# A change to a kernel

A Trainium2 kernel in raw Bass. Each change is traced through the code before it is run; then its result is given, and at the end why.

## The inputs

The reference program's inputs, by name, type and shape:

~~~text
x: float32 [12500, 256]
src: int32 [200000]
dst: int32 [200000]
edge_weight1: float32 [200000, 1]
L0_gnn_Wq: float32 [256, 256]
L0_gnn_Wk: float32 [256, 256]
L0_gnn_Wv: float32 [256, 256]
L0_gnn_Wp: float32 [256, 256]
L0_gnn_bp: float32 [256]
L0_gnn_ln1_g: float32 [256]
L0_gnn_ln1_b: float32 [256]
L0_gnn_ln2_g: float32 [256]
L0_gnn_ln2_b: float32 [256]
L0_gnn_W1: float32 [256, 1024]
L0_gnn_b1: float32 [1024]
L0_gnn_W2: float32 [1024, 256]
L0_gnn_b2: float32 [256]
L1_gnn_W_lin: float32 [256, 256]
L1_gnn_b_lin: float32 [256]
L1_gnn_W_gat: float32 [256, 256]
L1_gnn_attn_l: float32 [8, 32]
L1_gnn_attn_r: float32 [8, 32]
L1_gnn_gat_bias: float32 [256]
~~~

## The kernel

This version passes the check below. Parts that the changes do not touch are left out, as marked.

~~~python
from contextlib import ExitStack
import concourse.bass as bass
from concourse import mybir
F32 = mybir.dt.float32
I32 = mybir.dt.int32
ALU = mybir.AluOpType
ACT = mybir.ActivationFunctionType
AXX = mybir.AxisListType.X
P = 128
N, D, H, E = 12500, 256, 8, 200000
HD = D // H
FFN = 4 * D
# ... lines 13 to 15 left out
SPAN = 2 * P
NSPAN = -(-E // SPAN)
ST = 8
CH = 2 * ST
RW = CH + 1
# ... lines 21 to 26 left out
BIG = 1.0e30
# ... lines 28 to 31 left out
class Chain:
    def __init__(self, eng, sem, per):
        self.eng, self.sem, self.per, self.k, self.n = eng, sem, per, 0, 0
    def start(self, n):
        self.k, self.n = 0, n
    def did(self, ins):
        ins.then_inc(self.sem, 1)
        self.k += 1
    def sync(self):
        self.eng.wait_ge(self.sem, self.n * self.per + self.k)
    def seq(self, ins):
        self.did(ins)
        self.sync()
    def end(self):
        assert self.k == self.per, (self.k, self.per)
class Blk:
    def __init__(self, n, layer):
        self.n, self.layer, self.c = n, layer, n + layer * NB
        self.par, self.quad, self.half = n % 2, n % 4, n // 2
        self.slot, self.glap = n % RING[layer], n // RING[layer]
        self.live = 0 <= n < NB
# ... lines 53 to 75 left out
def wait(eng, sem, count):
    if isinstance(count, int) and count <= 0:
        return
    eng.wait_ge(sem, count)
def build(nc, x, last, edges, Wq, Wk, Wv, Wp, bp, g1, b1n, g2, b2n, W1, b1, W2, b2,
          Wl, bl, Wg, al, ar, gb, out):
    ctx = ExitStack()
    with ctx:
        def sb(name, shape, dt=F32):
            return ctx.enter_context(nc.sbuf_tensor(name, shape, dt))
        def sem(name):
            return ctx.enter_context(nc.semaphore(name))
        def dram(name, shape):
            return nc.dram_tensor(name, shape, F32, kind="Internal").ap()
        kv_tab = dram("kv_tab", (NPAD, KVW))
        q_tab = dram("q_tab", (NPAD, D))
        h_tab = dram("h_tab", (NPAD, D))
        ft_tab = dram("ft_tab", (NPAD, FTW))
# ... lines 94 to 101 stand in the diff
        tile_of = sb("tile_of", [P, NS])
        same = sb("same", [P, NS])
        tile_row = sb("tile_row", [1, NS], I32)
        endstep = sb("endstep", [1, NT], I32)
        endf = sb("endf", [1, NT])
        last_i = sb("last_i", [P, LC], I32)
        last_t = sb("last_t", [P, LC], I32)
        last_f = sb("last_f", [P, LC])
        last_s = sb("last_s", [P, LC])
        mhalf = sb("mhalf", [P, 1])
        GW = max(RING[0] * CH * KVW, RING[1] * CH * FTW)
        Gf = sb("Gf", [P, GW])[:, :]
        rows = [[Gf[:, k * CH * w:(k + 1) * CH * w].rearrange("p (c w) -> p c w", c=CH) for k in range(n)]
                for n, w in ((RING[0], KVW), (RING[1], FTW))]
        ef = sb("ef", [P, NB, CH, 4], I32)
        qs = sb("qs", [P, ST, D])
        oh = sb("oh", [P, 4, CH, P])
        oht = sb("oht", [P, 2, 4, P])
        oh0 = sb("oh0", [P, 2, 2])
        prod = sb("prod", [P, 2, 2, D])
        absd = sb("absd", [P, 2, 4, P])
        ev = sb("ev", [P, 4, 2, HV])
        acc = sb("acc", [P, 2, ST, HV])
        accr = sb("accr", [P, HV])
# ... lines 126 to 146 stand in the diff
        used = [0]
        def carve(n):
            a = used[0]
            used[0] += n
            assert used[0] <= GW
            return Gf[:, a:a + n]
        st = sb("st", [P, 4, 6])
        mv = sb("mv", [P, 4, 2])
# ... lines 155 to 175 left out
        dloc, lk = [ef[:, :, :, k].bitcast(F32) for k in (1, 2)]
        ohf = oh[:, :, :, :].rearrange("p a c n -> p (a c n)")
        accf = acc[:, :, :, :].rearrange("p a s n -> p (a s n)")
        cmp_ = [(ohf if c < 4 else accf)[:, (c % 4) * NS:(c % 4 + 1) * NS] for c in range(LC)]
        cmpe = [ev[:, :, :, :].rearrange("p a k n -> p (a k n)")[:, c * NT:(c + 1) * NT] for c in range(LC)]
        S_ = {}
        for name in """const_made gather_free stats_made setup_loaded path_dve path_pe w_loaded
            q_x0 q_x1 q_x2 q_x3 q_dve q_rstd q_relu q_tr q_hT q_mm q_ka q_st0 q_st1 q_st2 q_st3 q_vq
            m_w m_wge m_acc m_h m_x m_dve0 m_dve1 m_dve2 m_dve3 m_var1 m_var2 m_var3 m_rs1 m_rs2 m_rs3
            m_tr0 m_tr1 m_tr2 m_tr3 m_cp0 m_cp1 m_cp2 m_cp3 m_mm0 m_mm1 m_mm2 m_mm3 m_w1 m_gelu
            m_sxh m_sft m_rdacc m_fo m_xb m_hb m_h1b f_in0 f_in1 f_in2 f_in3 f_dve f_st0 f_st1""".split():
# ... lines 187 to 201 stand in the diff
        block = ctx.enter_context(nc.Block())
        def hc(ap):
            return ap.rearrange("p (h c) -> p h c", h=H)
        def hv(ap):
            return ap.rearrange("p (h w) -> p h w", h=H)
        @block.sync
        def _(sp):
            sp.dma_start(last_i[:, :], last.rearrange("(p c) -> p c", c=LC)).then_inc(S_["setup_loaded"], 16)
            for w, src in ((w_v, Wv), (w_kq[:, :, 0:D], Wk), (w_kq[:, :, D:2 * D], Wq)):
                sp.dma_start(w, src.rearrange("(k p) n -> p k n", p=P)).then_inc(S_["w_loaded"], 16)
            def q_load(t, k):
                wait(sp, S_["q_dve"], QN * (t - 3))
# ... lines 214 to 240 left out
            def q_rows(layer, B, s, t):
                tab, w = (q_tab, D) if layer == 0 else (er_tab, H)
                wait(sp, E_["qexp"], (B.c - 1) * ST + s + 1)
# ... lines 244 to 250 left out
            def edge_phase(layer):
# ... lines 252 to 254 left out
                for b in range(NB):
                    B, ahead = Blk(b, layer), Blk(b + 2, layer)
                    for s in range(ST):
                        q_rows(layer, B, s, tile(B, s))
                        if layer == 0 and ahead.live:
                            edge_rows(ahead, s, tile(ahead, s))
                for par in range(2):
                    sp.wait_ge(acs[layer][par], 16 * ST * (NB // 2))
# ... lines 263 to 271 left out
            def m_turn(t):
                if not isinstance(t, int) or t < NT:
                    wait(sp, S_["m_rdacc"], t)
                    e = sp.value_load(endstep[0:1, bass.ds(t, 1)], min_val=0, max_val=NS - 1)
                    sp.dma_start(at_in, sums[bass.ds(e * P, P), :]).then_inc(S_["m_acc"], 16)
                    wait(sp, S_["m_hb"], t)
                    sp.dma_start(ht, h_tab[bass.ds(t * P, P), :]).then_inc(S_["m_h"], 16)
                if not isinstance(t, int) or 2 <= t <= NT + 1:
                    wait(sp, S_["m_xb"], t - 2)
# ... lines 281 to 293 left out
            def f_load(t, k):
                wait(sp, S_["f_dve"], FIN * (t - 3))
# ... lines 296 to 307 left out
                f_turn(t, t)
            with sp.Fori(1, (NT - 3) // 4) as i:
                for k in range(4):
                    f_turn(4 * i + k, k)
            for t in range((NT - 3) // 4 * 4, NT):
                f_turn(t, t % 4)
            for par in range(2):
                sp.wait_ge(S_[f"f_st{par}"], 16 * (NT // 2))
# ... lines 316 to 327 stand in the diff
                      allow_small_or_imprecise_dtypes=True).then_inc(cm, 1)
            pool.iota(spanid[:, :], [[1, LC]], base=0, channel_multiplier=LC,
                      allow_small_or_imprecise_dtypes=True).then_inc(cm, 1)
            def rstd(k, ready, n, done):
# ... lines 332 to 338 stand in the diff
                tab = (kv_tab, ft_tab)[layer]
                ring = RING[layer]
                def turn(B):
                    if not B.live:
                        return
                    if layer == 0:
                        pool.wait_ge(efl[B.quad], 16 * ST * (B.n // 4 + 1))
                    for c in range(CH):
                        if c % 2 == 0 and B.n >= ring:
                            pool.wait_ge(E_["ev_made"], (B.c - ring) * ST + c // 2 + 1)
# ... lines 349 to 359 left out
            def m_turn(t):
                if on(2, t):
                    pool.wait_ge(S_["m_dve1"], M1 * (t - 2) + M1)
                    wait(pool, S_["m_dve2"], M2 * (t - 3) + 1)
                    pool.tensor_tensor(h1b, h1, v_b2, ALU.add).then_inc(S_["m_h1b"], 1)
# ... lines 365 to 367 left out
                if on(2, t):
                    pool.wait_ge(S_["m_x"], 16 * (t - 1))
                    wait(pool, S_["m_dve2"], M2 * (t - 3) + 5)
                    pool.tensor_tensor(xb, xt, v_b2n, ALU.add).then_inc(S_["m_xb"], 1)
                if on(0, t):
                    pool.wait_ge(S_["m_h"], 16 * (t + 1))
                    wait(pool, S_["m_dve1"], M1 * (t - 1) + 1)
                    pool.tensor_tensor(hb, ht, v_bp, ALU.add).then_inc(S_["m_hb"], 1)
            m_turns(pool, m_turn)
            pool.wait_ge(S_["m_sxh"], 16 * NT)
            pool.wait_ge(S_["m_sft"], 32 * NT)
            edge_phase(1)
        @block.scalar
# ... lines 381 to 387 stand in the diff
                    act.wait_ge(S_["q_dve"], QN * (t + 1))
                    wait(act, S_[f"q_st{a}"], 48 * laps[0])
                    act.activation(hts[a], qns[a], ACT.Relu).then_inc(S_["q_relu"], 1)
                if not isinstance(t, int) or 1 <= t <= NT:
                    act.wait_ge(S_["q_tr"], t)
                    wait(act, S_["q_mm"], t - 4)
                    copy(hTs[b], bank[b % 2][:, 0:D], S_["q_hT"])
                if not isinstance(t, int) or t >= 2:
                    act.wait_ge(S_["q_mm"], t - 1)
                    wait(act, S_[f"q_st{c}"], 48 * laps[2])
                    copy(kvos[c][:, 0:D], bank[2 + c % 2][:, 0:D], S_["q_ka"])
                    act.activation(qos[c], bank[2 + c % 2][:, D:2 * D], ACT.Copy,
                                   scale=float(HD) ** -0.5).then_inc(S_["q_ka"], 1)
            tiles(act, q_turn)
            def distances(B, g):
                if B.layer == 0 and g == 0:
                    act.wait_ge(E_["dloc_made"], B.n + 1)
                for k in range(4):
                    act.activation(absd[:, g % 2, k, :], lane[:, :], ACT.Abs, scale=-1.0,
                                   bias=dloc[:, B.n, 4 * g + k:4 * g + k + 1]).then_inc(E_["ohd"], 1)
            def onehots(B, g):
                act.wait_ge(E_["ohd"], 16 * B.c + 4 * g + 4)
                act.activation(oh[:, B.quad, 4 * g:4 * g + 4, :].rearrange("p c n -> p (c n)"),
                               absd[:, g % 2, :, :].rearrange("p c n -> p (c n)"), ACT.Relu, scale=-1.0,
                               bias=ones[:, 0:1]).then_inc(E_["oh_made"], 1)
            def turned(B, g):
                act.wait_ge(E_["oht_tr"], B.c * 4 + g + 1)
                if g == 2:
                    act.wait_ge(E_["oh0_made"], 2 * B.c + 2)
                copy(oht[:, g % 2, :, :].rearrange("p c n -> p (c n)"), bank[g % 2][:, :], E_["oht_cp"])
            def first_node(B):
                act.wait_ge(E_["oht_cp"], B.c * 4 + 1)
                copy(oh0[:, B.par, 0:1], oht[:, 0, 0, 0:1], E_["oh0_made"])
# ... lines 421 to 429 stand in the diff
                     bank[7][0:1, 0:3 * P].rearrange("p (q h c) -> p q h c", q=3, c=CH), E_["rows_cp"])
            def entering(B):
                act.wait_ge(E_["row"], ROW * B.c + 2)
                copy(xy[0:1, 0, :].rearrange("p (h c) -> p h c", c=CH),
# ... lines 434 to 444 stand in the diff
            def sum_store(layer, B, s):
                act.wait_ge(E_["accd"], B.c * ST + s + 1)
                act.dma_start(sums[bass.ds((B.n * ST + s) * P, P), :],
                              acc[:, B.par, s, :]).then_inc(acs[layer][B.par], 16)
            def edge_phase(layer):
                def turn(B):
                    A = B.on(-1)
                    for s in range(ST):
# ... lines 453 to 461 stand in the diff
                            C, r = step_at(B, s + 4)
                            if C.live:
                                turned(C, r // 2)
                            C, r = step_at(B, s + 6)
                            if C.live:
                                distances(C, r // 2)
                        else:
                            C, r = step_at(B, s + 5)
                            if C.live:
                                onehots(C, r // 2)
                        C, r = step_at(B, s - 14)
                        if C.live:
                            sum_store(layer, C, r)
                        if s == 1 and A.live:
                            entering(A)
                        if s == 3 and A.live:
                            weights(A)
# ... lines 479 to 489 left out
            def m_turn(t):
                if on(2, t):
                    act.wait_ge(S_["m_tr1"], t - 1)
                    copy(h1T, bank[4][:, 0:D], S_["m_cp1"])
                if on(4, t):
                    u = t - 4
                    act.wait_ge(S_["m_mm3"], u + 1)
                    wait(act, S_["m_sft"], 32 * u)
                    copy(hv(fo[:, 0:HV])[:, :, 0:HD], hv(bank[7][:, 0:D]), S_["m_fo"])
                    copy(fo[:, HV:FTW], bank[7][:, D:D + H], S_["m_fo"])
                    copy(ero, bank[7][:, D + H:D + 2 * H], S_["m_fo"])
                if on(2, t):
                    u = t - 2
                    for f in range(FC):
                        if f % 4 == 0:
                            act.wait_ge(S_["m_w1"], 2 * u + f // 4 + 1)
                        act.activation(gT[:, f * P:(f + 1) * P], bank[2 + f // 4][:, (f % 4) * P:(f % 4 + 1) * P],
                                       ACT.Gelu, bias=v_b1[:, f:f + 1]).then_inc(S_["m_gelu"], 1)
                if on(0, t):
                    act.wait_ge(S_["m_tr0"], t + 1)
                    copy(atT, bank[4][:, 0:D], S_["m_cp0"])
                if on(3, t):
                    u = t - 3
                    act.wait_ge(S_["m_tr2"], u + 1)
                    act.activation(h2T, bank[5][:, 0:D], ACT.Relu).then_inc(S_["m_cp2"], 1)
                    act.wait_ge(S_["m_mm2"], u + 1)
                    for c in range(2):
                        act.activation(hlT[:, c * P:(c + 1) * P], bank[6][:, c * P:(c + 1) * P], ACT.Identity,
                                       bias=v_bl[:, c:c + 1]).then_inc(S_["m_cp3"], 1)
            m_turns(act, m_turn)
            edge_phase(1)
        @block.tensor
        def _(pe):
            def mm(o, a, r, first=True, end=True):
# ... lines 524 to 530 stand in the diff
                for k in range(2):
                    mm(bank[4 + k][:, 0:half], ones[:, :], cmp_[c][:, k * half:(k + 1) * half],
                       c == 0, c == LC - 1)
                m = mm(bank[6][:, 0:NT], ones[:, :], cmpe[c], c == 0, c == LC - 1)
            m.then_inc(S_["path_pe"], 1)
            pe.wait_ge(S_["w_loaded"], 48)
            def q_turn(t, slots, laps):
                _, b, c = slots
                if not isinstance(t, int) or 1 <= t <= NT:
                    pe.wait_ge(S_["q_relu"], t)
                    wait(pe, S_["q_hT"], t - 2)
                    tr(bank[b % 2][:, 0:P], hts[b][:, 0:P])
                    tr(bank[b % 2][:, P:D], hts[b][:, P:D]).then_inc(S_["q_tr"], 1)
                if not isinstance(t, int) or t >= 2:
                    pe.wait_ge(S_["q_hT"], t - 1)
                    wait(pe, S_["q_vq"], t - 3)
                    wait(pe, S_["q_ka"], 2 * (t - 3))
                    for k in range(2):
                        mm(bank[2 + c % 2][:, :], hTs[c][:, k * P:(k + 1) * P], w_kq[:, k, :], k == 0, k == 1)
                    for k in range(2):
                        m = mm(bank[4 + c % 2][:, 0:D], hTs[c][:, k * P:(k + 1) * P], w_v[:, k, :], k == 0, k == 1)
                    m.then_inc(S_["q_mm"], 1)
            tiles(pe, q_turn)
            def turns(B, g):
                pe.wait_ge(E_["oh_made"], B.c * 4 + g + 1)
                for k in range(4):
                    m = tr(bank[g % 2][:, k * P:(k + 1) * P], oh[:, B.quad, 4 * g + k, :])
                m.then_inc(E_["oht_tr"], 1)
            def spread(layer, B, s):
                if s % 2 == 0:
                    pe.wait_ge(E_["oht_cp"], B.c * 4 + s // 2 + 1)
                pe.wait_ge(qld[s], 16 * (B.c + 1))
                if layer == 0:
                    wait(pe, E_["prodd"], B.c * ST + s - 1)
                elif s == 0:
                    wait(pe, E_["smade"], B.c - 1)
                for k in range(2):
                    a = oht[:, (s // 2) % 2, 2 * (s % 2) + k, :]
                    if layer == 0:
                        m = mm(bank[2 + s % 2][:, k * D:(k + 1) * D], a, qs[:, s, :])
                    else:
                        c = 2 * s + k
                        m = mm(bank[2 + B.par][:, c * H:(c + 1) * H], a, qs[:, s, 0:H])
                m.then_inc(E_["qexp"], 1)
            def agg(B, s):
                pe.wait_ge(E_["ev_made"], B.c * ST + s + 1)
                o = bank[4 + s % 2][:, 0:HV]
                mm(o, oh[:, B.quad, 2 * s, :], ev[:, s % 4, 0, :], True, False)
# ... lines 579 to 603 stand in the diff
                    for s in range(ST):
                        if s == 0 and A.live:
                            scores_turned(A)
                        if s % 2 == 0:
                            C, r = step_at(B, s + 4)
                            if C.live:
                                turns(C, r // 2)
                        C, r = step_at(B, s + 2)
                        if C.live:
                            spread(layer, C, r)
                        C, r = step_at(B, s - 12)
                        if C.live:
                            agg(C, r)
                        if s == 0 and A.live:
                            row_values(A)
                        if s == 1 and A.live:
# ... lines 620 to 627 stand in the diff
                for g in range(2):
                    turns(z, g)
                for s in range(2):
                    spread(layer, z, s)
                for b in range(NB + 2):
                    turn(Blk(b, layer))
            edge_phase(0)
            pe.wait_ge(S_["m_w"], 16 * 15)
            pe.wait_ge(S_["m_wge"], 1)
            def m_turn(t):
                def turned(b, at_, src, done):
                    tr(bank[b][:, at_:at_ + P], src[:, 0:P])
                    tr(bank[b][:, at_ + P:at_ + D], src[:, P:D]).then_inc(done, 1)
                def product(o, a, w, done):
                    for c in range(2):
                        m = mm(o, a[:, c * P:(c + 1) * P], w[:, c, :], c == 0, c == 1)
# ... lines 644 to 647 left out
                if on(4, t):
# ... lines 649 to 651 left out
                    wait(pe, S_["m_fo"], 3 * u)
                    product(bank[7][:, 0:D + 2 * H], hlT, w_ge, S_["m_mm3"])
                if on(2, t):
                    u = t - 2
                    pe.wait_ge(S_["m_cp1"], u + 1)
                    for f in range(FC):
                        for c in range(2):
                            m = mm(bank[2 + f // 4][:, (f % 4) * P:(f % 4 + 1) * P],
# ... lines 660 to 665 left out
                if on(2, t):
                    wait(pe, S_["m_dve2"], M2 * (u - 1) + 1)
                    for f in range(FC):
                        pe.wait_ge(S_["m_gelu"], FC * u + f + 1)
                        m = mm(bank[1][:, 0:D], gT[:, f * P:(f + 1) * P], w_2[:, f, :], f == 0, f == FC - 1)
# ... lines 671 to 674 left out
                if on(0, t):
                    pe.wait_ge(S_["m_cp0"], t + 1)
                    wait(pe, S_["m_dve1"], M1 * (t - 1) + 1)
                    product(bank[0][:, 0:D], atT, w_p, S_["m_mm0"])
                if on(3, t):
                    pe.wait_ge(S_["m_cp2"], t - 2)
                    for k in range(2):
                        for c in range(2):
                            m = mm(bank[6][:, k * P:(k + 1) * P], w_l[:, c, k * P:(k + 1) * P],
                                   h2T[:, c * P:(c + 1) * P], c == 0, c == 1)
                    m.then_inc(S_["m_mm2"], 1)
            m_turns(pe, m_turn)
            edge_phase(1)
# ... lines 688 to 702 stand in the diff
            c0.seq(V.tensor_copy(last_f[:, :], last_t[:, :]))
            c0.seq(V.tensor_tensor(last_s[:, :], last_f[:, :], spanid[:, :], ALU.add))
            for c in range(LC):
                V.tensor_scalar(cmp_[c], steps[:, :], last_s[:, c:c + 1], None,
                                ALU.is_gt).then_inc(S_["path_pe"], 1)
                V.tensor_scalar(cmpe[c], steps[:, 0:NT], last_f[:, c:c + 1], None,
                                ALU.is_ge).then_inc(S_["path_pe"], 1)
            dve.wait_ge(S_["path_pe"], 2 * LC + 1)
            half = NS // 2
            for k in range(2):
                c0.seq(V.tensor_tensor(tile_of[:, k * half:(k + 1) * half], steps[:, k * half:(k + 1) * half],
                                       bank[4 + k][:, 0:half], ALU.subtract))
            c0.seq(V.memset(same[:, 0:1], 0.0))
            c0.seq(V.tensor_tensor(same[:, 1:NS], tile_of[:, 1:NS], tile_of[:, 0:NS - 1], ALU.is_equal))
            c0.seq(V.tensor_tensor(endf[:, :], bank[6][0:1, 0:NT], steps[0:1, 0:NT], ALU.add))
            c0.seq(V.tensor_copy(endstep[:, :], endf[:, :]))
            fresh(c0)
            V.tensor_copy(tile_row[:, :], tile_of[0:1, :]).then_inc(S_["path_dve"], 1)
            cq = Chain(dve, S_["q_dve"], QN)
            def q_turn(t, slots, laps):
                if not isinstance(t, int) or t < NT:
# ... lines 724 to 726 left out
                    wait(dve, S_["q_relu"], t - 3)
                    cq.seq(V.bn_stats(st[:, 0, :], xts[a]))
                    dve.sem_inc(S_["stats_made"], 1)
                    cq.seq(V.bn_aggr(mv[:, 0, :], st[:, 0, :]))
                    V.tensor_scalar(vr[:, 0:1], mv[:, 0, 1:2], EPS, None, ALU.add).then_inc(S_["q_rstd"], 1)
                    dve.wait_ge(S_["q_rstd"], 2 * t + 2)
                    cq.did(V.tensor_scalar(qns[a], xts[a], mv[:, 0, 0:1], vr[:, 1:2],
                                           ALU.subtract, ALU.mult))
                    cq.end()
                if not isinstance(t, int) or t >= 2:
                    dve.wait_ge(S_["q_mm"], t - 1)
                    c = slots[2]
                    wait(dve, S_[f"q_st{c}"], 48 * laps[2])
# ... lines 740 to 742 left out
            def places(B):
                dve.wait_ge(efl[B.quad], 16 * ST * (B.n // 4 + 1))
                dst = ef[:, B.n, :, 1]
                V.tensor_tensor(lk[:, B.n, :], dst, ef[:, B.n, :, 2], ALU.not_equal).then_inc(E_["lk_made"], 1)
                V.scalar_tensor_tensor(
                    dloc[:, B.n, :].rearrange("p (s k) -> p s k", k=2),
                    tile_of[:, B.n * ST:(B.n + 1) * ST].unsqueeze(2).to_broadcast([P, ST, 2]), -float(P),
                    dst.rearrange("p (s k) -> p s k", k=2), ALU.mult, ALU.add).then_inc(E_["dloc_made"], 1)
            def outside(B):
# ... lines 752 to 755 left out
                V.scalar_tensor_tensor(mt[:, 0, :], dloc[:, B.n, :], -float(P - 1), dloc[:, B.n, :],
                                       ALU.add, ALU.mult).then_inc(E_["mt_made"], 1)
            def mask(layer, B):
                dve.wait_ge(E_["mt_made"], B.c + 1)
                if layer == 0:
                    V.tensor_scalar(mt[:, 1, :], mt[:, 0, :], 0.0, -BIG, ALU.is_gt,
                                    ALU.mult).then_inc(E_["mt2_made"], 1)
                else:
                    V.tensor_scalar(bm[:, B.quad, :], mt[:, 0, :], 0.0, -BIG, ALU.is_gt,
                                    ALU.mult).then_inc(E_["bm_made"], 1)
            def bias(B):
# ... lines 767 to 777 stand in the diff
                dve.wait_ge(E_["qexp"], u + 1)
                V.tensor_tensor(prod[:, s % 2, :, :], rows[0][B.slot][:, 2 * s:2 * s + 2, 0:D],
                                bank[2 + s % 2][:, :].rearrange("p (k n) -> p k n", k=2),
                                ALU.mult).then_inc(E_["prodd"], 1)
            def reduce(B, s):
                dve.wait_ge(E_["prodd"], B.c * ST + s + 1)
                V.tensor_reduce(hc(sred[:, :])[:, :, 2 * s:2 * s + 2].rearrange("p h c -> p c h"),
                                prod[:, s % 2, :, :].rearrange("p k (h w) -> p k h w", h=H), AXX,
                                ALU.add).then_inc(E_["redd"], 1)
            def scores(layer, B):
                dve.wait_ge(E_["bm_made"], B.c + 1)
                if layer == 0:
                    dve.wait_ge(E_["redd"], B.c * ST + ST)
                else:
                    dve.wait_ge(E_["sadd"], 2 * B.n + 2)
                V.tensor_tensor(hc(S[:, :]), hc((sred, slk)[layer][:, :]),
                                bm[:, B.quad, :].unsqueeze(1).to_broadcast([P, H, CH]),
                                ALU.add).then_inc(E_["smade"], 1)
            def el_er(B):
                dve.wait_ge(gat[1][B.slot][0], 16 * CH * (B.glap + 1))
                dve.wait_ge(E_["qexp"], B.c * ST + ST)
                V.tensor_tensor(hc(sred[:, :]), rows[1][B.slot][:, :, HV:FTW].rearrange("p c h -> p h c"),
                                bank[2 + B.par][:, 0:P].rearrange("p (c h) -> p h c", h=H),
                                ALU.add).then_inc(E_["sadd"], 1)
            def leaky(B):
# ... lines 803 to 845 stand in the diff
                    dve.wait_ge(E_["accd"], B.c * ST)
                V.tensor_tensor(hv(accr[:, :]), hv(acc[:, 1 - B.par, ST - 1, :]),
                                rm[:, B.par, :].unsqueeze(2).to_broadcast([P, H, HD + 1]),
                                ALU.mult).then_inc(E_["resc"], 1)
            def weigh(layer, B, s):
                if s == 0:
                    dve.wait_ge(E_["ex_made"], B.c + 1)
                val = rows[0][B.slot][:, 2 * s:2 * s + 2, KVW - HV:KVW] if layer == 0 else \
                    rows[1][B.slot][:, 2 * s:2 * s + 2, 0:HV]
                V.tensor_tensor(ev[:, s % 4, :, :].rearrange("p k (h w) -> p k h w", h=H),
                                val.rearrange("p k (h w) -> p k h w", h=H),
                                hc(ex[:, B.par, :])[:, :, 2 * s:2 * s + 2].rearrange("p h k -> p k h")
                                .unsqueeze(3).to_broadcast([P, 2, H, HD + 1]),
                                ALU.mult).then_inc(E_["ev_made"], 1)
            def add(layer, B, s):
                dve.wait_ge(E_["agg"], B.c * ST + s + 1)
                if s:
                    prev = acc[:, B.par, s - 1, :]
                    dve.wait_ge(E_["accd"], B.c * ST + s)
                else:
                    prev = accr[:, :]
                    dve.wait_ge(E_["resc"], B.c + 1)
                    wait(dve, acs[layer][B.par], 16 * ST * B.half)
                V.scalar_tensor_tensor(acc[:, B.par, s, :], prev, same[:, B.n * ST + s:B.n * ST + s + 1], bank[4 + s % 2][:, 0:HV],
                                       ALU.mult, ALU.add).then_inc(E_["accd"], 1)
            def edge_phase(layer):
                def turn(B):
                    A, C = B.on(-1), B.on(2)
                    for s in range(ST):
                        V_, v = step_at(B, s - 12)
                        W_, w = step_at(B, s - 13)
                        if B.live:
                            if layer == 0:
# ... lines 879 to 884 stand in the diff
                            rescaled(A)
# ... lines 886 to 898 stand in the diff
                            elif s == 7:
                                leaky(B)
                        if s == 1 and A.live:
                            row_scans(A)
                        if C.live:
                            if s == 4 and layer == 0:
                                places(C)
# ... lines 906 to 909 left out
                            if s == 7 and layer == 0:
                                bias(C)
                        if W_.live:
                            add(layer, W_, w)
                        if s == 7 and B.live:
                            scores(layer, B)
                for b in range(2):
# ... lines 917 to 921 left out
                    if layer == 0:
                        bias(z)
# ... lines 924 to 927 left out
            c1 = Chain(dve, E_["init1"], 99)
            c1.start(0)
            c1.seq(V.memset(fo[:, 0:HV], 1.0))
            for c in range(2):
                for k, v in enumerate((v_al, v_ar)):
                    c1.seq(V.tensor_tensor(wtmp, w_ge[:, c, 0:D], v, ALU.mult))
                    c1.seq(V.tensor_reduce(w_ge[:, c, D + k * H:D + (k + 1) * H], hv(wtmp), AXX, ALU.add))
            dve.sem_inc(S_["m_wge"], 1)
            def stats(ch, k, src):
                ch.seq(V.bn_stats(st[:, k, :], src))
                dve.sem_inc(S_["stats_made"], 1)
                ch.seq(V.bn_aggr(mv[:, k, :], st[:, k, :]))
                V.tensor_scalar(vr[:, 2 * k:2 * k + 1], mv[:, k, 1:2], EPS, None, ALU.add).then_inc(S_[f"m_var{k}"], 1)
            def centre(ch, k, src, g, dst):
                ch.seq(V.scalar_tensor_tensor(dst, src, mv[:, k, 0:1], g, ALU.subtract, ALU.mult))
            def scale(ch, k, src, b, dst, n):
                dve.wait_ge(S_[f"m_rs{k}"], n + 1)
                ch.seq(V.scalar_tensor_tensor(dst, src, vr[:, 2 * k + 1:2 * k + 2], b, ALU.mult, ALU.add))
            def m_turn(t):
                if on(0, t):
                    ch = Chain(dve, S_["m_dve0"], M0)
                    ch.start(t)
                    dve.wait_ge(S_["m_acc"], 16 * (t + 1))
                    ch.seq(V.tensor_scalar(den[:, 0:H], hv(at_in)[:, :, HD], 1e-30, None, ALU.max))
                    ch.seq(V.reciprocal(den[:, H:2 * H], den[:, 0:H]))
                    wait(dve, S_["m_tr0"], t)
                    V.tensor_tensor(hv(at), hv(at_in)[:, :, 0:HD],
                                    den[:, H:2 * H].unsqueeze(2).to_broadcast([P, H, HD]),
                                    ALU.mult).then_inc(S_["m_rdacc"], 1)
                    ch.end()
                if on(3, t):
                    u = t - 3
                    ch = Chain(dve, S_["m_dve2"], M2)
                    ch.start(u)
                    dve.wait_ge(S_["m_mm1"], u + 1)
                    dve.wait_ge(S_["m_h1b"], u + 1)
                    ch.seq(V.tensor_tensor(z, bank[1][:, 0:D], h1b, ALU.add))
                    stats(ch, 2, z)
                    centre(ch, 2, z, v_g2, z2)
                if on(4, t):
                    dve.wait_ge(S_["m_tr3"], t - 3)
                    wait(dve, S_["m_sxh"], 16 * (t - 4))
                    V.tensor_tensor(xh, bank[5][:, D:2 * D], xm, ALU.add).then_inc(S_["m_dve3"], 1)
                    dve.wait_ge(S_["m_dve3"], t - 3)
                if on(3, t):
                    dve.wait_ge(S_["m_xb"], u + 1)
                    scale(ch, 2, z2, xb, xm, u)
                    stats(ch, 3, xm)
                if on(1, t):
                    c1_ = Chain(dve, S_["m_dve1"], M1)
# ... lines 978 to 980 left out
                    c1_.did(V.tensor_tensor(y, bank[0][:, 0:D], hb, ALU.add))
                if on(3, t):
                    dve.wait_ge(S_["m_rs3"], u + 1)
                    wait(dve, S_["m_tr2"], u)
                    ch.seq(V.tensor_scalar(h2, xm, mv[:, 3, 0:1], vr[:, 7:8], ALU.subtract, ALU.mult))
                    ch.end()
                if on(1, t):
# ... lines 988 to 990 left out
                    wait(dve, S_["m_tr1"], t - 1)
                    wait(dve, S_["m_h1b"], t - 1)
                    scale(c1_, 1, y2, v_b1n, h1, t - 1)
                    c1_.end()
# ... lines 995 to 998 left out
            cf = Chain(dve, S_["f_dve"], FIN)
            def f_turn(t, k, lap):
                par = k % 2
                cf.start(t)
                dve.wait_ge(S_[f"f_in{k}"], 32 * (lap + 1))
                wait(dve, S_[f"f_st{par}"], 16 * (2 * lap + k // 2))
                a, d, o = fin_a[par], fin_d[par], fin_o[par]
                cf.seq(V.tensor_scalar(d[:, 0:H], hv(fin_in[k])[:, :, HD], 1e-30, None, ALU.max))
                cf.seq(V.reciprocal(d[:, H:2 * H], d[:, 0:H]))
                cf.seq(V.tensor_tensor(hv(a), hv(fin_in[k])[:, :, 0:HD],
                                       d[:, H:2 * H].unsqueeze(2).to_broadcast([P, H, HD]), ALU.mult))
                cf.seq(V.tensor_tensor(o, a, v_gb, ALU.add))
                cf.seq(V.scalar_tensor_tensor(a, o, 0.01, o, ALU.mult, ALU.max))
                cf.seq(V.tensor_tensor(o, a, fin_xh[k], ALU.add))
                cf.end()
# ... lines 1014 to 1023 left out
def kernel(**inputs):
# ... lines 1025 to 1034 left out
    bias = np.concatenate([a["edge_weight1"].reshape(-1).view(np.int32), i32(pad + SPAN, 0)])
    edges = np.stack([src, dst, prev, bias], -1).reshape(NSPAN + 1, 2, P, 4).transpose(0, 2, 1, 3)
# ... lines 1037 to 1046 left out
~~~

## The check

Each version is built for the chip and then run in the instruction-level simulator with its race detector on. The run must end, and the outputs must be finite and agree with the reference within bounds. A version can fail by a data race, a semaphore race, a deadlock, NaN or inf, wrong values, a read of memory that it has not written, or a refusal by the build. The simulator fills memory that was never written with NaN and refuses most reads of bytes that still belong to an earlier tile.

## Change 1, to the kernel above

~~~diff
--- before.py
+++ after.py
@@ -94,8 +94,10 @@
         er_tab = dram("er_tab", (NPAD, H))
         xh_tab = dram("xh_tab", (NPAD, D))
         sums = dram("sums", (NS * P, HV))
-        ident = sb("ident", [P, P])
+        tri = sb("tri", [P, 3 * P + 1])
+        ident, upto, after = tri[:, 0:P], tri[:, P + 1:2 * P + 1], tri[:, 2 * P + 1:3 * P + 1]
         ones = sb("ones", [P, P])
+        mones = sb("mones", [1, P])
         lane = sb("lane", [P, P])
         steps = sb("steps", [P, NS])
         spanid = sb("spanid", [P, LC])
@@ -126,21 +128,20 @@
         mt = sb("mt", [P, 2, CH])
         bm = sb("bm", [P, 4, CH])
         arep = sb("arep", [P, P])
-        ats = sb("ats", [P, P + 1])
-        wa = sb("wa", [P, 1])
+        lnk = sb("lnk", [P, 3 * P + 1])
         sred = sb("sred", [P, P])
         slk = sb("slk", [P, P])
         S = sb("S", [P, P])
-        scan1 = sb("scan1", [P, P])
+        scan1 = sb("scan1", [P, P + 1])
         scan2 = sb("scan2", [P, P + 1])
         wlf = sb("wlf", [1, 3, H * RW + 1])
         U = sb("U", [1, H * RW + 1])
         Y = sb("Y", [1, H * RW + 1])
-        ct = sb("ct", [1, H])
         xy = sb("xy", [1, 2, P])
-        rx = sb("rx", [1, H])
-        rexp = sb("rexp", [1, H])
+        rx = sb("rx", [P, H])
+        rexp = sb("rexp", [P, H])
         rm = sb("rm", [P, 2, H])
+        mx = sb("mx", [P, P])
         df = sb("df", [P, P])
         ex = sb("ex", [P, 2, P])
         bank = [ctx.enter_context(nc.psum_tensor(f"bank{i}", [P, 512], F32)) for i in range(8)]
@@ -187,15 +188,15 @@
             S_[name] = sem(name)
         E_ = {}
         for name in """dloc_made lk_made mt_made mt2_made bm_made arep_made pat ats_made ohd oh_made oht_tr
-            oht_cp oh0_made qexp prodd redd sadd smade s_tr scan_a rows_mm rows_cp row xy_cp cols_mm scan_b rx_made
-            r_exp r_mm rm_made m_tr dmade ex_made ev_made agg accd resc init0 init1""".split():
+            oht_cp oh0_made qexp prodd redd sadd smade s_tr scan_a rows_mm rows_cp row xy_cp cols_mm carried scan_b rx_made
+            r_exp rm_made m_tr dmade ex_made ev_made agg accd resc init0 init1""".split():
             E_[name] = sem(name)
         qld = [sem(f"qld{s}") for s in range(ST)]
         efl = [sem(f"efl{k}") for k in range(4)]
         acs = [[sem(f"acs{layer}{p}") for p in range(2)] for layer in range(2)]
         gat = [[[sem(f"gat{p}_{s}") for s in range(ST)] for p in range(2)],
                [[sem(f"gath{k}")] for k in range(RING[1])]]
-        ROW = 4
+        ROW = 2
         M0, M1, M2 = 2, 5, 8
         QN = 3
         FIN = 6
@@ -316,12 +317,18 @@
         @block.gpsimd
         def _(pool):
             cm = S_["const_made"]
-            pool.memset(ident[:, :], 0.0).then_inc(cm, 1)
+            pool.memset(tri[:, 0:P + 1], 0.0).then_inc(cm, 1)
+            pool.memset(tri[:, P + 1:3 * P + 1], 1.0).then_inc(cm, 1)
             pool.memset(ones[:, :], 1.0).then_inc(cm, 1)
             pool.memset(mhalf[:, :], -0.5).then_inc(cm, 1)
-            pool.wait_ge(cm, 3)
+            pool.memset(mones[:, :], -1.0).then_inc(cm, 1)
+            pool.wait_ge(cm, 5)
             pool.affine_select(out=ident[:, :], in_=ident[:, :], compare_op=ALU.not_equal, fill=1.0,
                                base=0, pattern=[[-1, P]], channel_multiplier=1).then_inc(cm, 1)
+            pool.affine_select(out=upto[:, :], in_=upto[:, :], compare_op=ALU.is_ge, fill=0.0,
+                               base=0, pattern=[[1, P]], channel_multiplier=-1).then_inc(cm, 1)
+            pool.affine_select(out=after[:, :], in_=after[:, :], compare_op=ALU.is_ge, fill=0.0,
+                               base=-1, pattern=[[-1, P]], channel_multiplier=1).then_inc(cm, 1)
             pool.iota(lane[:, :], [[1, P]], base=0, channel_multiplier=0,
                       allow_small_or_imprecise_dtypes=True).then_inc(cm, 1)
             pool.iota(steps[:, :], [[1, NS]], base=0, channel_multiplier=0,
@@ -332,7 +339,7 @@
                 pool.wait_ge(ready, n + 1)
                 pool.tensor_tensor(vr[:, 2 * k + 1:2 * k + 2], vr[:, 2 * k:2 * k + 1], mhalf[:, :],
                                    ALU.pow).then_inc(done, 1)
-            pool.wait_ge(cm, 7)
+            pool.wait_ge(cm, 11)
             with pool.Fori(0, NT) as t:
                 rstd(0, S_["q_rstd"], 2 * t, S_["q_rstd"])
             def edge_phase(layer):
@@ -381,7 +388,7 @@
         def _(act):
             def copy(o, i_, s):
                 act.activation(o, i_, ACT.Copy).then_inc(s, 1)
-            act.wait_ge(S_["const_made"], 7)
+            act.wait_ge(S_["const_made"], 11)
             def q_turn(t, slots, laps):
                 a, b, c = slots
                 if not isinstance(t, int) or t < NT:
@@ -421,9 +428,13 @@
                 act.activation(oh0[:, B.par, 1:2], oht[:, 0, 0, 0:1], ACT.Identity, scale=-1.0,
                                bias=ones[:, 0:1]).then_inc(E_["oh0_made"], 1)
             def links(B):
+                if B.layer == 0:
+                    act.wait_ge(E_["lk_made"], B.n + 1)
+                act.activation(hc(arep[:, :]), lk[:, B.n, :].unsqueeze(1).to_broadcast([P, H, CH]), ACT.Copy,
+                               scale=-BIG).then_inc(E_["arep_made"], 1)
+            def link_sums(B):
                 act.wait_ge(E_["pat"], B.c + 1)
-                act.activation(ats[:, 0:P], bank[7][:, 0:P], ACT.Copy,
-                               accum_out=wa[:, 0:1]).then_inc(E_["ats_made"], 1)
+                copy(lnk[:, :], bank[7][:, 0:3 * P + 1], E_["ats_made"])
             def row_values(B):
                 act.wait_ge(E_["rows_mm"], B.c + 1)
                 copy(wlf[0:1, :, 1:].rearrange("p q (h c) -> p q h c", c=RW)[:, :, :, 0:CH],
@@ -434,11 +445,17 @@
                      U[0:1, 0:H * RW].rearrange("p (h c) -> p h c", c=RW)[:, :, 0:CH], E_["xy_cp"])
                 copy(xy[0:1, 1, :].rearrange("p (h c) -> p h c", c=CH),
                      Y[0:1, 1:].rearrange("p (h c) -> p h c", c=RW)[:, :, 1:RW], E_["xy_cp"])
+            def carried(B):
+                copy(wlf[0:1, 1, 0:H * RW].rearrange("p (h c) -> p h c", c=RW)[:, :, 0],
+                     U[0:1, 0:H * RW].rearrange("p (h c) -> p h c", c=RW)[:, :, CH], E_["carried"])
             def rescale(B):
-                act.wait_ge(E_["row"], ROW * B.c + 3)
-                act.activation(rx[:, :], ct[:, :], ACT.Relu).then_inc(E_["rx_made"], 1)
+                act.wait_ge(E_["cols_mm"], B.c + 1)
+                act.activation(rx[:, :], bank[7][:, 392:392 + H], ACT.Relu).then_inc(E_["rx_made"], 1)
                 act.wait_ge(E_["rx_made"], B.c + 1)
                 act.activation(rexp[:, :], rx[:, :], ACT.Exp, scale=-1.0).then_inc(E_["r_exp"], 1)
+                act.wait_ge(E_["r_exp"], B.c + 1)
+                act.activation(rm[:, B.par, :], rexp[:, :], ACT.Identity, scale=oh0[:, B.par, 0:1],
+                               bias=oh0[:, B.par, 1:2]).then_inc(E_["rm_made"], 1)
             def weights(B):
                 act.wait_ge(E_["dmade"], B.c + 1)
                 act.activation(ex[:, B.par, :], df[:, :], ACT.Exp).then_inc(E_["ex_made"], 1)
@@ -453,9 +470,12 @@
                         if s == 1 and A.live:
                             row_values(A)
                         if s == 2 and A.live:
+                            carried(A)
                             rescale(A)
+                        if s == 4 and B.live:
+                            links(B)
                         if s == 6 and B.live:
-                            links(B)
+                            link_sums(B)
                             if B.on(1).live:
                                 first_node(B.on(1))
                         if s % 2 == 0:
@@ -524,7 +544,7 @@
                 return nc.tensor.matmul(o, a, r, start=first, stop=end)
             def tr(o, i_):
                 return nc.tensor.transpose(o, i_, ident[:, :])
-            pe.wait_ge(S_["const_made"], 7)
+            pe.wait_ge(S_["const_made"], 11)
             pe.wait_ge(S_["path_pe"], 2 * LC)
             half = NS // 2
             for c in range(LC):
@@ -579,25 +599,27 @@
                 mm(o, oh[:, B.quad, 2 * s + 1, :], ev[:, s % 4, 1, :], False, True).then_inc(E_["agg"], 1)
             def scores_turned(B):
                 pe.wait_ge(E_["smade"], B.c + 1)
-                tr(bank[6][:, 1:P + 1], S[:, :]).then_inc(E_["s_tr"], 1)
+                tr(bank[6][:, 0:P], S[:, :]).then_inc(E_["s_tr"], 1)
             def row_values(B):
                 pe.wait_ge(E_["scan_a"], 2 * B.c + 2)
-                for q, v in enumerate((wa[:, 0:1], scan1[:, P - 1:P], scan2[:, 0:1])):
+                for q, v in enumerate((lnk[:, 2 * P:2 * P + 1], scan1[:, P:P + 1], scan2[:, 0:1])):
                     m = mm(bank[7][0:1, q * P:(q + 1) * P], v, ident[:, :])
                 m.then_inc(E_["rows_mm"], 1)
             def columns(B):
                 pe.wait_ge(E_["xy_cp"], 2 * B.c + 2)
+                u_ = U[0:1, 0:H * RW].rearrange("p (h c) -> p h c", c=RW)[:, :, 0]
+                y_ = Y[0:1, 1:].rearrange("p (h c) -> p h c", c=RW)[:, :, 0]
+                mm(bank[7][:, 392:392 + H], ones[0:1, :], y_, True, False)
+                mm(bank[7][:, 392:392 + H], mones[0:1, :], u_, False, True)
                 mm(bank[7][:, 384:385], xy[0:1, 0, :], ones[0:1, 0:1])
                 mm(bank[7][:, 385:386], xy[0:1, 1, :], ones[0:1, 0:1]).then_inc(E_["cols_mm"], 1)
             def maxima_turned(B):
                 pe.wait_ge(E_["scan_b"], 2 * B.c + 2)
-                tr(bank[6][:, 2 * P:3 * P], scan2[:, 1:P + 1]).then_inc(E_["m_tr"], 1)
-            def rescale(B):
-                pe.wait_ge(E_["r_exp"], B.c + 1)
-                mm(bank[7][:, 392:392 + H], ones[0:1, :], rexp[0:1, :]).then_inc(E_["r_mm"], 1)
+                tr(bank[6][:, 2 * P:3 * P], scan1[:, 1:P + 1]).then_inc(E_["m_tr"], 1)
             def links_turned(B):
                 pe.wait_ge(E_["arep_made"], B.c + 1)
-                tr(bank[7][:, 0:P], arep[:, :]).then_inc(E_["pat"], 1)
+                wait(pe, E_["scan_b"], 2 * B.c)
+                mm(bank[7][:, 0:3 * P + 1], arep[:, :], tri[:, :]).then_inc(E_["pat"], 1)
             def edge_phase(layer):
                 def turn(B):
                     A = B.on(-1)
@@ -620,8 +642,6 @@
                             columns(A)
                         if s == 2 and A.live:
                             maxima_turned(A)
-                        if s == 3 and A.live:
-                            rescale(A)
                         if s == 5 and B.live:
                             links_turned(B)
                 z = Blk(0, layer)
@@ -688,15 +708,14 @@
         @block.vector
         def _(dve):
             V = nc.vector
-            dve.wait_ge(S_["const_made"], 7)
+            dve.wait_ge(S_["const_made"], 11)
             dve.wait_ge(S_["setup_loaded"], 16)
             def fresh(ch):
                 ch.did(V.memset(wlf[:, :, :], -BIG))
-                ch.did(V.memset(bank[6][:, 0:1], -BIG))
                 ch.seq(V.memset(acc[:, 1, ST - 1, :], 0.0))
             c0 = Chain(dve, E_["init0"], 99)
             c0.start(0)
-            c0.did(V.memset(ats[:, P:P + 1], 0.0))
+            c0.did(V.memset(scan1[:, 0:1], -BIG))
             for kvo in kvos:
                 c0.did(V.memset(kvo[:, D:KVW], 1.0))
             c0.seq(V.tensor_scalar(last_t[:, :], last_i[:, :], 7, None, ALU.logical_shift_right))
@@ -767,11 +786,6 @@
                 dve.wait_ge(E_["mt2_made"], B.n + 1)
                 V.tensor_tensor(bm[:, B.quad, :], mt[:, 1, :], ef[:, B.n, :, 3].bitcast(F32),
                                 ALU.add).then_inc(E_["bm_made"], 1)
-            def links(B):
-                if B.layer == 0:
-                    dve.wait_ge(E_["lk_made"], B.n + 1)
-                V.tensor_scalar(hc(arep[:, :]), lk[:, B.n, :].unsqueeze(1).to_broadcast([P, H, CH]),
-                                -BIG, None, ALU.mult).then_inc(E_["arep_made"], 1)
             def product(B, s):
                 u = B.c * ST + s
                 dve.wait_ge(gat[0][B.slot][s], 32 * (B.glap + 1))
@@ -803,43 +817,35 @@
                 dve.wait_ge(E_["sadd"], 2 * B.n + 1)
                 V.scalar_tensor_tensor(slk[:, :], sred[:, :], 0.2, sred[:, :],
                                        ALU.mult, ALU.max).then_inc(E_["sadd"], 1)
-            def chunk_scans(B):
+            def chunk_scan(B):
                 dve.wait_ge(E_["s_tr"], B.c + 1)
                 dve.wait_ge(E_["ats_made"], B.c + 1)
-                V.tensor_tensor_scan(scan1[:, :], ats[:, 0:P], bank[6][:, 1:P + 1], -BIG,
+                V.tensor_tensor_scan(scan1[:, 1:P + 1], lnk[:, 0:P], bank[6][:, 0:P], -BIG,
                                      ALU.add, ALU.max).then_inc(E_["scan_a"], 1)
-                V.tensor_tensor_scan(scan2[:, P::-1], ats[:, P::-1], bank[6][:, P::-1], -BIG,
+            def chunk_maxima(B):
+                dve.wait_ge(E_["scan_a"], 2 * B.c + 1)
+                V.tensor_tensor_scan(scan2[:, P::-1], lnk[:, P::-1], scan1[:, P::-1], -BIG,
                                      ALU.add, ALU.max).then_inc(E_["scan_a"], 1)
             def row_scans(B):
-                r = Chain(dve, E_["row"], ROW)
-                r.start(B.c)
                 dve.wait_ge(E_["rows_cp"], B.c + 1)
                 w_, l_, f_ = [wlf[0:1, q, :] for q in range(3)]
                 n = H * RW
-                r.did(V.tensor_tensor_scan(U[0:1, 0:n], w_[:, 0:n], l_[:, 0:n], -BIG, ALU.add, ALU.max))
-                r.seq(V.tensor_tensor_scan(Y[0:1, n:0:-1], w_[:, n:0:-1], f_[:, n:0:-1], -BIG,
-                                           ALU.add, ALU.max))
-                u_ = U[0:1, 0:n].rearrange("p (h c) -> p h c", c=RW)
-                y_ = Y[0:1, 1:].rearrange("p (h c) -> p h c", c=RW)
-                r.did(V.tensor_tensor(ct[:, :], y_[:, :, 0], u_[:, :, 0], ALU.subtract))
-                r.did(V.tensor_copy(l_[:, 0:n].rearrange("p (h c) -> p h c", c=RW)[:, :, 0], u_[:, :, CH]))
-                r.end()
-            def whole_scans(B):
+                V.tensor_tensor_scan(U[0:1, 0:n], w_[:, 0:n], l_[:, 0:n], -BIG,
+                                     ALU.add, ALU.max).then_inc(E_["row"], 1)
+                V.tensor_tensor_scan(Y[0:1, n:0:-1], w_[:, n:0:-1], f_[:, n:0:-1], -BIG,
+                                     ALU.add, ALU.max).then_inc(E_["row"], 1)
+            def from_left(B):
                 dve.wait_ge(E_["cols_mm"], B.c + 1)
-                V.tensor_tensor_scan(scan1[:, :], ats[:, 0:P], bank[6][:, 1:P + 1], bank[7][:, 384:385],
-                                     ALU.add, ALU.max).then_inc(E_["scan_b"], 1)
+                V.scalar_tensor_tensor(mx[:, :], lnk[:, P + 1:2 * P + 1], bank[7][:, 384:385], scan2[:, 1:P + 1],
+                                       ALU.add, ALU.max).then_inc(E_["scan_b"], 1)
+            def from_right(B):
                 dve.wait_ge(E_["scan_b"], 2 * B.c + 1)
-                V.tensor_tensor_scan(scan2[:, P:0:-1], ats[:, P:0:-1], scan1[:, P - 1::-1],
-                                     bank[7][:, 385:386], ALU.add, ALU.max).then_inc(E_["scan_b"], 1)
+                V.scalar_tensor_tensor(scan1[:, 1:P + 1], lnk[:, 2 * P + 1:3 * P + 1], bank[7][:, 385:386], mx[:, :],
+                                       ALU.add, ALU.max).then_inc(E_["scan_b"], 1)
             def below_maximum(B):
                 dve.wait_ge(E_["m_tr"], B.c + 1)
                 V.tensor_tensor(df[:, :], S[:, :], bank[6][:, 2 * P:3 * P],
                                 ALU.subtract).then_inc(E_["dmade"], 1)
-            def rescale(B):
-                dve.wait_ge(E_["r_mm"], B.c + 1)
-                dve.wait_ge(E_["oh0_made"], 2 * B.c + 2)
-                V.tensor_scalar(rm[:, B.par, :], bank[7][:, 392:392 + H], oh0[:, B.par, 0:1],
-                                oh0[:, B.par, 1:2], ALU.mult, ALU.add).then_inc(E_["rm_made"], 1)
             def rescaled(B):
                 dve.wait_ge(E_["rm_made"], B.c + 1)
                 if B.n:
@@ -879,6 +885,10 @@
                                 product(B, s)
                             elif s == 7:
                                 el_er(B)
+                        if s == 0 and A.live:
+                            chunk_scan(A)
+                        if s == 2 and A.live:
+                            from_left(A)
                         if s == 3 and A.live:
                             below_maximum(A)
                         if s == 5 and A.live:
@@ -886,13 +896,9 @@
                         if V_.live:
                             weigh(layer, V_, v)
                         if s == 0 and A.live:
-                            chunk_scans(A)
+                            chunk_maxima(A)
                         if s == 2 and A.live:
-                            whole_scans(A)
-                        if s == 4 and A.live:
-                            rescale(A)
-                        if s == 4 and B.live:
-                            links(B)
+                            from_right(A)
                         if B.live:
                             if layer == 0:
                                 reduce(B, s)
~~~

### Trace

1. Hunks in order.
- Buffers: `ident` becomes a slice of `tri` [P,385], beside `upto` and `after`. `mones` and `mx` are new. `lnk` [P,385] replaces `ats`/`wa`, and `scan1` gains a column. `ct` goes, and `rx`/`rexp` become [P,H].
- Semaphores: `carried` replaces `r_mm`; `ROW` goes from 4 to 2.
- Pool: more constants, with `const_made` waits 7 -> 11.
- ACT: takes over `links`, adds `link_sums` and `carried`, and computes `rm`.
- PE: `s_tr` target moves to bank 6 0:P. `columns` adds two matmuls into bank 7 392:400. `rescale` goes, and `links_turned` becomes a 385-column product.
- DVE: the bank 6 memset goes and a `scan1[:, 0:1]` memset is added. `links`, `rescale`, `ct` and the carry copy go. The scans are split into four functions placed around `weigh`.

2. Constants. Pool increments before `pool.wait_ge(cm, 5)` are tri, tri, ones, mhalf, mones = 5. Three selects and three iotas give 11, as every reader awaits. `upto` keeps n-p >= 0, so column n sums p <= n. `after` keeps p-n-1 >= 0, so it sums p > n. Column P stays 0. The widths 128+1+128+128 = 385 match `lnk` and fit one 512-word bank.

3. Does the new algebra give the old maxima? `arep`^T times `tri` gives links in 0:128, zero at 128, prefix sums at 129:257 (column 256 = 2P is the total, formerly `wa`), and suffix sums at 257:385. Forward scan: `scan1[k+1] = max(state+lnk[k], score[k])`. Backward scan over index 128..0: at j the link `lnk[j]` meets `scan1[j]`, so each element receives the maximum of its own run inside the chunk. At j=0 it meets -BIG and leaves the run plus link 0, as before. An entering value X reaches n through links p <= n, and Y through links p > n; the old scans added exactly those. Sums reach about -1.3e32, which is finite, and an unbroken run sums to zero. The values agree.

4. Is `scan1[:, 0:1]` still -BIG when read? It is memset in `c0`, and a later `seq` waits on the whole chain count. Both writers touch only 1:P+1, so it lasts through layer 1. Bank 6 column 0 is no longer read as a sentinel, so its removed memset has no reader left. Whether an unseen line waits on a fixed `init0` count is not shown; the printed waits use the chain's own k.

5. Block c on bank 7. `links_turned` waits `arep_made` c+1 and `scan_b` 2c. For c=0 the second wait vanishes and nothing has read the columns. For c=1 it awaits 2, meaning both `from_left(0)` and `from_right(0)` have finished with 384/385 and `lnk`. For c=NB in layer 1 it awaits 2*NB, produced by the tail turn of layer 0. ACT's read of 392:400 is followed by its own `rx_made` wait, then `links` and `arep_made`, so the PE write is behind it as well. The `lnk` overwrite waits `pat`, which follows those same reads, and PE's `row_values` read is earlier in PE order.

6. `arep` is overwritten by ACT at s=4. Its previous reader is the matmul counted by `pat`, which ACT awaited in `link_sums` at s=6 one block before. In layer 1 `lk_made` is skipped, but ACT awaited every block's in layer 0.

7. `row_values` writes bank 7 0:384 after `scan_a` 2c+2; `chunk_scan` had waited `ats_made`, so ACT's copy is over. `columns` writes after `xy_cp` 2c+2, which lies behind `rows_cp` and both row scans. The first matmul at 392 starts and the second accumulates there. Only then do 384 and 385 start, clearing bits but not data (the Trainium skill, PSUM). The result is y-u on all partitions. The difference 1e30 against an empty carry gives exp(-1e30)=0, not NaN.

8. After `cols_mm`, ACT reads 392:400 while DVE may read 384:385 as a pointer scalar. Is this a conflict? The bytes are disjoint and both accesses are reads, so there is no data race by bytes. The Trainium skill's PSUM page says that on silicon two engines reading one bank and quadrant at once do collide. Nothing orders this pair: `rescale` and `from_left` both wait only on `cols_mm` c+1. It stays open, depending on whether the check counts read against read.

9. The carry. ACT `carried(A)` reads U column 16 and writes `wlf[0,1,17h]`. `entering` had already waited `ROW*c+2`, now both scans. `row_values` fills 17h+1..17h+16, so nothing overlaps. Nobody waits `carried`; does the next `row_scans` see the write? It waits `rows_cp` c+2, incremented by a later ACT instruction. ACT is a strict FIFO, and before that increment ACT also waits `rm_made`-dependent work: DVE's `rescaled(A)` waits `rm_made`, which is behind `carried`. The layer-1 `fresh` memset also comes after that DVE wait. U is rewritten only after `rows_cp`, which follows PE's `columns` too.

10. Step 9 spoke of ACT waiting on such work; the precise edge is DVE at s=5 waiting `rm_made`, incremented after `carried` in ACT order. The closure is the same.

11. `rm` on ACT. `oh0[A]` is written at s=6 of the turn before A. `turned(.., 2)` for A waits `oh0_made` 2c+2 at s=0 of turn A, a turn before `rescale(A)`, so the removed DVE wait is covered. `rx`->`rexp`->`rm` each have a wait. `oh0` of that parity is rewritten at s=6, after `first_node` waits `oht_cp` for the copy in `turned` at s=4, which ACT issues later than the read at s=2. `rm` of one parity is rewritten two blocks later, after `cols_mm`, which is behind DVE's `rescaled`. The scale and bias are [P,1] SBUF operands, which ACT accepts.

12. Same-engine DVE dependences: `chunk_maxima` waits `scan_a` 2c+1. `from_left` gets `scan2` through `cols_mm`. `from_right` waits `scan_b` 2c+1 and overwrites `scan1` after PE's read behind `rows_mm`. PE's transpose waits 2c+2, and the next `chunk_scan` waits an `s_tr` later in PE order. Each DVE instruction has at most one PSUM tensor input.

13. Deadlock by turn.
- s=0: PE `s_tr`; DVE product, `chunk_scan`, weigh, `chunk_maxima`; PE agg then `row_values`. Agg needs that weigh, which stands behind `chunk_scan` and so needs `s_tr` and, from the previous turn, `ats_made`.
- s=1: ACT rows, DVE scans, ACT entering, PE columns.
- s=2: ACT rescale and DVE `from_left` need columns from s=1. PE agg needs weigh between the two DVE steps, then transposes.
- s=3: `below_maximum`, then `weights`.
- s=4, 5, 6: links, product, copy; `scan_b` 2c was met at s=2.
- Turn NB drains the last block the same way. No cycle appears.

14. Space: +257+128+255+1-8+128 words, about 3 KiB per partition; RING is not shown, so the total cannot be formed. The semaphore count is unchanged.

15. Weighing: no certain fault was found. The riskiest new access is the 385-column write into bank 7 and the `lnk` copy behind it, closed by `wait(pe, E_["scan_b"], 2 * B.c)`. The remaining doubts are the read-read meeting on bank 7, then SBUF space. The forecast is a pass.

Verdict before the run: it passes the check (chance of passing: 82 in 100).

### Result

The version failed with a data race.

~~~text
PsumBankConflict: PSUM bank conflict (core 0): Activation READ(bank7) and the earlier DVE READ(bank7) both use PSUM bank 7, partitions 0-31, and nothing orders them: the earlier instruction is DVE instruction #563 and engine Activation is only synchronized with DVE instructions through #561.
Prior Instruction I-99815 : DVE TensorScalarPtr wait:S[cols_mm]>=1 out=[dt.float32@mx_set:[[128, 128], [1, 128]]] in=[dt.float32@lnk_set+129:[[385, 128], [1, 128]], dt.float32@bank7_set+384:[[512, 128], [1, 1]], dt.float32@scan2_set+1:[[129, 128], [1, 128]]] op0=AluOpType.add reverse0=False op1=AluOpType.max reverse1=False apply_transpose=False is_tensor_scalar_addr=False is_scalar_tensor_tensor=True is_tensor_tensor_scan=False negate_second_output=False  update:S[scan_b]++1
Current Instruction I-62910 : ACT Activation wait:S[cols_mm]>=1 out=[dt.float32@rx_set:[[8, 128], [1, 8]]] in=[dt.float32@bank7_set+392:[[512, 128], [1, 8]], 0, 1, 0] func=ActivationFunctionType.Relu  update:S[rx_made]++1
  Fi
~~~

## Trying a fix

Step 8 found this: DVE #563, `from_left` reading `bank7` column 384, and ACT's Relu reading column 392 both wait only `cols_mm` >= 1. A DVE wait on `rx_made` in `from_left` supplies the order and covers `from_right`, which follows through `scan_b`.

~~~diff
--- before.py
+++ after.py
@@ -836,4 +836,5 @@
                                      ALU.add, ALU.max).then_inc(E_["row"], 1)
             def from_left(B):
+                dve.wait_ge(E_["rx_made"], B.c + 1)
                 dve.wait_ge(E_["cols_mm"], B.c + 1)
                 V.scalar_tensor_tensor(mx[:, :], lnk[:, P + 1:2 * P + 1], bank[7][:, 384:385], scan2[:, 1:P + 1],
~~~

`rx_made` c+1 comes from ACT's only read of columns 392 to 399, so both later DVE reads of bank 7 follow it. ACT needs just `cols_mm` and work of earlier steps there, so no cycle forms. The next PE write is already behind `arep_made` and `scan_b`, and the next `rx_made` increment follows this wait. No space or semaphore is added. The remaining risk is a hidden fault in `carried` or a left-out line. Chance of passing: 85 in 100.

The patched version passed the check.

The run confirms that the wait on `rx_made` orders every reported pair and leaves no deadlock; the patched version was not run on a chip. It cures the fault. `from_left` can no longer overlap the Relu, an overlap that the bank rule forbids anyway, and the rest of the change stands. The older wait on `cols_mm` in `from_left` is now implied. The printed lines show no other place to mend.

## Why change 1 failed

The rule that decides the case is the one on the Trainium skill's PSUM page: two engines must be kept apart by bank and 32-partition quadrant, two reads included, even where the bytes are disjoint.

Before the change, both readers of these columns, `whole_scans` and the old `rescale`, were on DVE, and PE wrote column 392 only after `maxima_turned` had waited for both `scan_b` counts.

On a chip the skill page reports error 1004 and mostly wrong read data for such collisions. These reads are short, so a hit depends on timing (not run).

The trace in hindsight. Step 8 found the exact pair and the missing edge, quoted the collision rule, then left it "open, depending on whether the check counts read against read". Step 15 named the 385-column write as the riskiest new access, though that write was ordered, and forecast a pass with the pair left open. The skill page states that reads against reads are included, so the missing edge should have weighed against a pass before the run. The words "no data race by bytes" are true, but they do not clear the pair, since PSUM is ruled by bank and quadrant.

Step 13 listed ACT rescale and DVE `from_left` together at s=2, but asked only about deadlock.

Step 9's conclusion holds, and so does its remark that ACT waits on work dependent on `rm_made`: `sum_store` waits `accd`, which lies behind `resc` and so behind `rm_made`. Step 10 names the DVE wait in that chain. Recounted, the 11 constants, the 385 columns and the growth of 761 words (3044 bytes) hold. The patched version passed with all of them unchanged.

To carry over. When a PSUM access is added or moves from one engine to another, list every other engine's access to that bank and quadrant, pointer scalars included, and require that waits order each pair, directly or through other engines, even for two reads of different columns released by the same semaphore count.
